# A change to a kernel

A Trainium2 kernel in raw Bass. Each change is traced through the code before it is run; then its result is given, and at the end why.

## The inputs

From the reference program:

~~~python
kernel_name = 'mk_flamingo_gated_d2_seqx_r4_3807a4'
~~~

The reference program's inputs, by name, type and shape:

~~~text
x: float32 [16, 256, 256]
ctx_1024: float32 [16, 256, 256]
g_xattn: float32 [2]
g_ffn: float32 [2]
L0_xattn_Wq: float32 [256, 256]
L0_xattn_bq: float32 [256]
L0_xattn_Wk: float32 [256, 256]
L0_xattn_bk: float32 [256]
L0_xattn_Wv: float32 [256, 256]
L0_xattn_bv: float32 [256]
L0_xattn_Wo: float32 [256, 256]
L0_xattn_bo: float32 [256]
L0_ffn_gate_w: float32 [8, 256]
L0_ffn_w1: float32 [8, 256, 896]
L0_ffn_w2: float32 [8, 896, 256]
L0_ffn_w3: float32 [8, 256, 896]
L1_xattn_Wq: float32 [256, 256]
L1_xattn_bq: float32 [256]
L1_xattn_Wk: float32 [256, 256]
L1_xattn_bk: float32 [256]
L1_xattn_Wv: float32 [256, 256]
L1_xattn_bv: float32 [256]
L1_xattn_Wo: float32 [256, 256]
L1_xattn_bo: float32 [256]
L1_ffn_router_weight: float32 [16, 256]
L1_ffn_e_bias: float32 [16]
L1_ffn_gate_w: float32 [16, 128, 256]
L1_ffn_up_w: float32 [16, 128, 256]
L1_ffn_down_w: float32 [16, 256, 128]
L1_ffn_sh_gate_w: float32 [256, 256]
L1_ffn_sh_up_w: float32 [256, 256]
L1_ffn_sh_down_w: float32 [256, 256]
~~~

## The kernel

This version passes the check below. Parts that the changes do not touch are left out, as marked.

~~~python
import math
from contextlib import ExitStack
import numpy as np
import concourse.bass as bass
from concourse import mybir
F32 = mybir.dt.float32
I32 = mybir.dt.int32
F16 = mybir.dt.float16
U32 = mybir.dt.uint32
ACT = mybir.ActivationFunctionType
ALU = mybir.AluOpType
AX = mybir.AxisListType
P = 128
D = 256
KT = D // P
B, S = 16, 256
TT = S // P
NT = B * TT
CAP = 80
RT = 8
# ... lines 21 to 24 left out
G = H // GH
EPS = 1e-5
TILES1 = RT * 4 + 16
# ... lines 28 to 34 stand in the diff
SPLIT_FIRST = {(13, 3): 0, (13, 5): 1, (13, 7): 2, (14, 1): 3, (14, 3): 4, (14, 5): 5}
SCALE_GROUPS = ((0, 2), (2, 4), (4, 8), (8, 12), (12, 16))
# ... lines 37 to 41 left out
def flamingo_kernel(nc, a, out):
# ... lines 43 to 50 left out
    mv = sb("mean_var", [P, NT, 2], F32)
# ... lines 52 to 58 left out
    stats = sb("bn_stats", [P, TT, 6], F32)
    agg = sb("bn_aggregate", [P, TT, 2], F32)
    psum = nc.alloc_psum_tensor("ps", [P, 8, 512], F32)
# ... lines 62 to 82 left out
    PER = dict(xn=1, tx=1, tc=1, kp=1, qp=1, vp=1, sc=8, mx=8, av=4, ot=2, ont=1, y=1,
               xh=1, ch=1, kh=1, qh=1, vv=1, ex=8, take=2, oh=1,
               xl=1, cl=1, kl=1, ql=1, max=8, rd=2, on=2, ol=1, xnew=1, st=2, agg=2,
               krot=1, qrot=1, kf=1, qf=1, qdup=1, mask=8, neg=2)
    rope_only = ("krot", "qrot", "kf", "qf", "neg")
    asem = {k: sem("a_" + k) for k in PER}
# ... lines 89 to 102 left out
    r_ready, zero_set = sem("r_constants_and_zeros"), sem("zero_set")
# ... lines 104 to 106 left out
    pos_done, pos_read, idx_ready = sem("r_positions"), sem("r_positions_read"), sem("r_rows_ready")
# ... lines 108 to 178 left out
        first, end = SCALE_GROUPS[group]
# ... lines 180 to 184 left out
    def pair_first(dve, L, p, k):
        if L or p or k:
            dve.wait_ge(scaled, PAIR_STEPS * (B // 2 * L + p) + k)
        if k == 0:
            dve.wait_ge(asem["agg"], 2 * B * L + 4 * (p + 1))
        scale_ops(nc.vector, slice(2 * p * TT, 2 * (p + 1) * TT), k).then_inc(scaled, 1)
    def pair_newton(pool, L, p, k):
        pool.wait_ge(scaled, PAIR_STEPS * (B // 2 * L + p) + k)
        c = slice(2 * p * TT, 2 * (p + 1) * TT)
        var, r, h = mv[:, c, 1], rstd[:, c], nwt[:, c]
        if k == PAIR_STEPS - 2:
            ins = pool.tensor_tensor(h, mv[:, c, 0], r, ALU.mult)
        elif k == PAIR_STEPS - 1:
            ins = pool.tensor_scalar(nmr[:, c], h, -1.0, None, ALU.mult)
        elif k % 4 == 2:
            ins = pool.tensor_tensor(h, r, r, ALU.mult)
        elif k % 4 == 3:
            ins = pool.tensor_tensor(h, h, var, ALU.mult)
        elif k % 4 == 0:
            ins = pool.tensor_scalar(h, h, -0.5, 1.5, ALU.mult, ALU.add)
        else:
            ins = pool.tensor_tensor(r, r, h, ALU.mult)
        ins.then_inc(scaled, 1)
# ... lines 208 to 241 left out
    def route_lower(pool, L, q):
        n, t0 = q // 4, q % 4 * TT
        pool.wait_ge(x_hi, B * L + q + 1)
        pool.tensor_tensor(row_halves[L][:, n % 3, t0:t0 + TT, 1, :], rows_xn[L][:, q % 2, :, :],
                           row_halves[L][:, n % 3, t0:t0 + TT, 0, :], ALU.subtract).then_inc(x_lo, 1)
    def route_logits(pe, n, bank, first=0, end=RT):
# ... lines 248 to 266 left out
    def route_choose(dve, n, bank, part):
        V = nc.vector
# ... lines 269 to 297 left out
    def route_place(dve, n, bank, part):
        V = nc.vector
        here = slice(n * RT, (n + 1) * RT)
        if part == 0:
            dve.wait_ge(pos_done, n + 1)
            for k in range(2):
                last = V.tensor_tensor(r_tmp[:, 0, k, :, :].rearrange("p (b t) e -> p t b e", t=TT),
                                       r_oh[:, k, :, :].rearrange("p (b t) e -> p t b e", t=TT),
                                       psum[:, bank, 0:RT * E0].rearrange("p (t b e) -> p t b e", t=TT, e=E0),
                                       ALU.mult)
                last.then_inc(pos_read, 1)
            dve.wait_ge(pos_read, 2 * (n + 1))
            link(dve, V.tensor_reduce(r_pk[:, :, :, :].rearrange("p a k t -> p (a k t)"),
                                      r_tmp[:, :, :, :, :].rearrange("p a k t e -> p (a k t) e"), AX.X, ALU.add))
        if part == 1:
            V.tensor_scalar(r_keep[:, :, :], r_pk[:, 0, :, :], float(CAP), None, ALU.is_le)
            link(dve, V.scalar_tensor_tensor(r_row[:, :, :], r_tf[:, :, :].rearrange("p t k -> p k t"), float(ROWS0),
                                             r_pk[:, 0, :, :], ALU.mult, ALU.add))
            link(dve, V.tensor_tensor(r_row[:, :, :], r_row[:, :, :],
                                      r_base[:, here].unsqueeze(1).broadcast_to([P, 2, RT]), ALU.add))
            link(dve, V.tensor_scalar(r_far[:, :, :], r_keep[:, :, :], -float(1 << 20), float(1 << 20),
                                      ALU.mult, ALU.add))
            V.tensor_tensor(r_sidx[:, :, here], r_row[:, :, :], r_far[:, :, :], ALU.add).then_inc(idx_ready, 1)
        if part == 2:
            V.tensor_tensor(gidx[:, here, :].rearrange("p t k -> p k t"), r_row[:, :, :], r_keep[:, :, :], ALU.mult)
            link(dve, V.tensor_tensor(r_pk[:, 1, :, :], r_pk[:, 1, :, :], r_keep[:, :, :], ALU.mult))
            link(dve, V.tensor_scalar(gw[:, here, :].rearrange("p t k -> p k t"), r_pk[:, 1, :, :],
                                      gate[:, 1:2], None, ALU.mult))
    def route_scatter(pool, n, j):
        if j == 0:
            pool.wait_ge(disp_zeroed, DISP_ZEROED)
            pool.wait_ge(idx_ready, n + 1)
            pool.wait_ge(x_lo, 4 * (n + 1))
            if n >= 2:
                pool.wait_ge(sent[n % 2], 256)
        t, k = j // 2, j % 2
        pool.indirect_dma_start(disp, bass.IndirectOffsetOnAxis(ap=r_sidx[:, k, n * RT + t:n * RT + t + 1], axis=0),
                                r_xhl[:, n % 3, t, :, :].rearrange("p s d -> p (s d)").bitcast(F32), None,
                                bounds_check=E0 * ROWS0 - 1, oob_is_err=False).then_inc(sent[n % 2], 16)
# ... lines 337 to 355 left out
    def setup(v, kT2, qT2, half, later):
# ... lines 357 to 378 left out
        with nc.Block() as block:
# ... lines 380 to 445 left out
            def _(act):
                A = nc.scalar.activation
# ... lines 448 to 547 left out
        V, iota = nc.vector, r1["iota"]
# ... lines 549 to 558 left out
        V = nc.vector
# ... lines 560 to 607 left out
        V = nc.vector
        here = slice(n * RT, (n + 1) * RT)
        pos, tiles, end, first, erow = r1["positions"], r1["tiles"], r1["end"], r1["first"], r1["expert_row"]
# ... lines 611 to 648 left out
    def route1_logits(pe, xT, bank, first=0, end=RT):
# ... lines 650 to 698 left out
    def attention(L):
# ... lines 700 to 728 left out
        stt = sb("row_stats", [P, TT, 6], F32)
# ... lines 730 to 749 left out
        def need(eng, name, m, k=0):
            if 0 <= m < B:
                value = (m if name in rope_only else B * L + m) * PER[name] + k + 1
                if waited_for.get((eng, name), 0) < value:
                    waited_for[eng, name] = value
                    eng.wait_ge(asem[name], value)
# ... lines 756 to 774 left out
        with nc.Block() as block:
# ... lines 776 to 846 left out
            def _(pe):
                mm = nc.tensor.matmul
                def input_transposes(m, bank, src, counter):
# ... lines 850 to 853 left out
                    last.then_inc(asem[counter], 1)
                def project(t, bank, src, wt, bias, counter):
# ... lines 856 to 863 left out
                    if t == TT - 1:
                        last.then_inc(asem[counter], 1)
                def scores_and_maxima(i, s):
# ... lines 867 to 884 left out
                    def score(kt, second):
# ... lines 886 to 893 left out
                        if kt == TT - 1 and second:
                            last.then_inc(asem["sc"], 1)
                    def maximum(t):
# ... lines 897 to 902 left out
                        if t == TT - 1:
                            last.then_inc(asem["mx"], 1)
# ... lines 905 to 911 left out
                def values(i, g):
# ... lines 913 to 921 left out
                    last.then_inc(asem["av"], 1)
                def tokens_of_o(m, t):
# ... lines 924 to 931 left out
                    last.then_inc(asem["ot"], 1)
                def columns_of_o(m):
# ... lines 934 to 938 left out
                    last.then_inc(asem["ont"], 1)
                taken = [0, 0, 0]
                def bank4_free():
                    if taken[0]:
                        pe.wait_ge(xT_out, B * L + taken[0])
                    if taken[1]:
                        pe.wait_ge(sg_ready if L else sh_ready, taken[1])
                    if taken[2] and L:
                        pe.wait_ge(pos1_out, taken[2])
                    elif taken[2]:
                        pe.wait_ge(pos_read, 2 * taken[2])
                def route(i, s):
                    if s in (2, 6) and i % 2 and 0 <= i - 5 < ROUTED_SEQS[L]:
                        q = i - 5 + s // 4
                        need(pe, "xl", i + 3)
                        if s == 6:
                            need(pe, "qrot" if causal_band else "ql", i + 3)
                        bank4_free()
                        route_transposes(pe, L, q, 4)
                        taken[0] = q + 1
                    if s in (2, 3) and i % 4 == 0 and 0 <= i // 4 - 2 < (2 if L else 3):
                        n, t0, t1 = i // 4 - 2, (s - 2) * QT, (s - 1) * QT
                        if s == 2:
                            need(pe, "xl", i + 3)
                            bank4_free()
# ... lines 964 to 970 left out
                            route_logits(pe, n, 4, t0, t1)
                        if s == 3:
# ... lines 973 to 985 stand in the diff
                        route(i, s)
                        x3, x2, x0 = 0 <= i + 3 < B, 0 <= i + 2 < B, 0 <= i < B
                        o1, o2 = 0 <= i - 1 < B, 0 <= i - 2 < B
                        if s == 0:
                            if x3:
                                need(pe, "xn", i + 3)
                                need(pe, "qrot" if causal_band else "ql", i + 2)
                                bank4_free()
# ... lines 994 to 1017 left out
                        if s == 4 and x3:
                            need(pe, "xh", i + 3)
                            need(pe, "xl", i + 3)
                            bank4_free()
# ... lines 1022 to 1035 left out
                                columns_of_o(i - 1)
                            if x0:
                                values(i, 2)
# ... lines 1039 to 1045 stand in the diff
                A = nc.scalar.activation
                def exp(i, s):
                    g, jp = step(s)
                    need(act, "sc", i, s)
                    need_latest(act, ("av", i, g - 2) if g >= 2 else ("av", i - 1, g + 2))
                    A(pr[:, g % 2, 2 * jp:2 * jp + 2, :], SC[:, :, 0:SPAN], ACT.Exp,
                      scale=1.0 / math.sqrt(DH)).then_inc(asem["ex"], 1)
                def upper(dst, bank, counter):
                    A(dst, psum[:, bank, :].rearrange("p (c s) -> p c s", c=KT), ACT.Copy).then_inc(asem[counter], 1)
# ... lines 1055 to 1058 left out
                def take(m, k):
                    need(act, "av", m, 2 * k + 1)
                    need(act, "ot", m - 1, 1)
                    A(o[:, 2 * k:2 * k + 2, :], psum[:, 6, :].rearrange("p (g s) -> p g s", g=2), ACT.Copy)\
                     .then_inc(asem["take"], 1)
                bank_of = {b_: psum[:, b_, :].rearrange("p (a d) -> p a d", d=DH) for b_ in (4, 5)}
                def upper_k(m):
                    need(act, "kf" if causal_band else "kp", m)
                    need_slots(act, "k1", m - 1)
                    A(slots_of(kT1).rearrange("p a (u d) -> p a u d", u=2),
                      (heads_of(kf) if causal_band else bank_of[5]).unsqueeze(2).broadcast_to([P, TT * H, 2, DH]),
                      ACT.Copy).then_inc(asem["kh"], 1)
                def upper_q(m):
# ... lines 1072 to 1074 left out
                    A(slots_of(qT2[:, m % 3])[:, :, 0:DH], heads_of(qf) if causal_band else bank_of[4], ACT.Copy)\
                     .then_inc(asem["qdup"], 1)
                    A(slots_of(qT1)[:, :, 0:DH], heads_of(qf) if causal_band else bank_of[4], ACT.Copy)\
                     .then_inc(asem["qh"], 1)
                def norm(m):
# ... lines 1080 to 1086 left out
                    last.then_inc(asem["xn"], 1)
                def route(i, s):
# ... lines 1089 to 1104 left out
                    if L and s == 3 and i in ROUTE_PLACE and ROUTE_PLACE[i][0] < 2:
                        act.wait_ge(pos_done, RG + ROUTE_PLACE[i][0] + 1)
                        take_positions1(act, ROUTE_PLACE[i][0], 4)
                norm(0)
                for i in range(-3, B + 2):
                    for s in range(8):
# ... lines 1111 to 1117 left out
                        if s == 0:
# ... lines 1119 to 1122 left out
                            if x2:
                                need(act, "vp", i + 2)
                                need(act, "av", i - 2, 3)
                                A(v[:, (i + 2) % 4].rearrange("p t h r -> p (t h) r")[:, :, 0:DH], bank_of[5],
                                  ACT.Copy).then_inc(asem["vv"], 1)
                        if s == 1:
                            if o1:
                                take(i - 1, 1)
# ... lines 1131 to 1138 left out
                        if s == 5 and x0:
                            take(i, 0)
# ... lines 1141 to 1147 left out
                            need(act, "y", i - 2)
                            upper(oT[:, 0], 7, "oh")
# ... lines 1150 to 1158 stand in the diff
                def mask(i, s):
                    g, jp = step(s)
# ... lines 1161 to 1163 left out
                    pool.tensor_tensor(two, two, half[:, :].unsqueeze(1).unsqueeze(1).broadcast_to([P, 2, 2, P]),
                                       ALU.mult).then_inc(asem["mask"], 1)
                kslots = [t.rearrange("p t h r -> p (t h) r") for t in (kT1, kT2)]
                def lower_k(m):
                    need(pool, "kh", m)
                    need_slots(pool, "k2", m - 1)
                    pool.tensor_tensor(kslots[1][:, :, 0:DH], kf[:, :, :].rearrange("p t (h d) -> p (t h) d", d=DH),
                                       kslots[0][:, :, 0:DH], ALU.subtract).then_inc(asem["kl"], 1)
                def lower_q(m):
# ... lines 1173 to 1175 left out
                    pool.tensor_tensor(first[:, :, DH:SLOT], qf[:, :, :].rearrange("p t (h d) -> p (t h) d", d=DH),
                                       first[:, :, 0:DH], ALU.subtract).then_inc(asem["ql"], 1)
                def sums(m, f_, r_, rot, ready):
# ... lines 1179 to 1189 stand in the diff
                        if count == 8 and j + s < 2 * RT:
# ... lines 1191 to 1199 stand in the diff
                            pool.wait_ge(rows_ready, n + 1)
                            pool.wait_ge(x_lo, B + 4 * (n + 1))
# ... lines 1202 to 1205 left out
                for i in range(-3, B + 3):
                    for s in range(8):
# ... lines 1208 to 1211 left out
                        if causal_band and i in GATHER_AT:
# ... lines 1213 to 1215 left out
                            elif s % 2:
# ... lines 1217 to 1230 left out
            def _(dve):
                V = nc.vector
                def maximum(m, s):
# ... lines 1234 to 1246 left out
                    last.then_inc(asem["max"], 1)
                    if causal_band and s % 4 == 3:
                        half = slice(s // 4 * 8, s // 4 * 8 + 8)
                        need(dve, "max", m, s)
                        V.tensor_copy(qT2[:, m % 3, :, half, DH], bmax[:, :, half]).then_inc(asem["neg"], 1)
                def lower(dst, bank, hi, counter):
                    V.tensor_tensor(dst, psum[:, bank, :].rearrange("p (c s) -> p c s", c=KT), hi, ALU.subtract)\
                     .then_inc(asem[counter], 1)
                def rotate(m, bank, f_, r_, proj, counter, last_read):
# ... lines 1256 to 1265 left out
                    V.tensor_tensor(r4[:, :, :, h8:DH], by_head[:, :, :, 0:h8], table(sin, h8, DH), ALU.mult)\
                     .then_inc(asem[counter], 1)
                def reciprocals(m, t):
                    need(dve, "ot", m, t)
                    heads = psum[:, 7, :].rearrange("p (h r) -> p h r", r=SLOT)
                    V.reciprocal(rd[:, t, :], heads[:, :, DH]).then_inc(asem["rd"], 1)
                def normalise(m, t):
                    heads = psum[:, 7, :].rearrange("p (h r) -> p h r", r=SLOT)
                    need(dve, "rd", m, t)
                    V.tensor_tensor(on[:, t, :].rearrange("p (h d) -> p h d", h=H), heads[:, :, 0:DH],
                                    rd[:, t, :].unsqueeze(2).broadcast_to([P, H, DH]), ALU.mult)\
                     .then_inc(asem["on"], 1)
# ... lines 1278 to 1280 left out
                def route(i, s):
# ... lines 1282 to 1285 left out
                    if not L and 0 <= n < 2 and at in (3, 5, 7, 9, 11):
                        route_choose(dve, n, 4, (at - 3) // 2)
                    if not L and n == 2 and 3 <= at < 8:
                        route_choose(dve, n, 4, at - 3)
                    if not L and i in ROUTE_PLACE and 1 <= s - ROUTE_PLACE[i][2] < 4:
                        route_place(dve, *ROUTE_PLACE[i][0:2], s - ROUTE_PLACE[i][2] - 1)
                    if L and 0 <= n < 2 and at in (5, 7, 9, 11, 13):
# ... lines 1293 to 1298 stand in the diff
                        o1, o2, o3 = 0 <= i - 1 < B, 0 <= i - 2 < B, 0 <= i - 3 < B
                        if s == 3 and o2:
                            need(dve, "y", i - 2)
                            both = x[:, (i - 2) * TT:(i - 1) * TT, :]
                            V.tensor_tensor(both, psum[:, 7, :].rearrange("p (t d) -> p t d", t=TT), both, ALU.add)\
                             .then_inc(asem["xnew"], 1)
# ... lines 1305 to 1311 left out
                            need(dve, "oh", i - 2)
                            lower(oT[:, 1], 7, oT[:, 0], "ol")
# ... lines 1314 to 1328 stand in the diff
                        if s == 5 and x3 and causal_band:
                            rotate(i + 3, 4, qf, qr, "qp", "qrot", "ql")
                        if s == 5 and x3 and not causal_band:
                            need(dve, "qh", i + 3)
                            V.tensor_tensor(slots["q1"][:, :, DH:SLOT], bank_of[4], slots["q1"][:, :, 0:DH],
                                            ALU.subtract).then_inc(asem["ql"], 1)
                        if s == 7 and x3 and causal_band:
                            rotate(i + 3, 5, kf, kr, "kp", "krot", "kl")
                        if s == 7 and x3 and not causal_band:
                            need(dve, "kh", i + 3)
                            need_slots(dve, "k2", i + 2)
# ... lines 1340 to 1348 stand in the diff
                                m, at = COMBINE_AT[L][i][s // apart], s % apart
                                if at == 0 and causal_band:
# ... lines 1351 to 1362 left out
                        if not causal_band:
                            if (i, s - 1) in SPLIT_FIRST:
                                first.split_lower(dve, 0, SPLIT_FIRST[i, s - 1])
# ... lines 1366 to 1374 stand in the diff
            stack.close()
        else:
# ... lines 1377 to 1379 left out
    h_done, s_done, g_done = sem("f_h_done"), sem("f_silu"), sem("f_gated")
    hh, hl = sem("f_hidden_hi"), sem("f_hidden_lo")
    CHUNKS0, FT0 = 40, 7
    w16 = nc.dram_tensor("experts_f16", (P, 2, 18, 768), F16, kind="Internal").ap()
    class FirstExperts:
        def __init__(self):
            FT = F0 // P
            CH = 256
            NC = ROWS0 // CH
            CT = CH // P
            STEPS = E0 * NC
# ... lines 1391 to 1394 left out
            LAST_USE = [max(q for q in range(STEPS) if ORDER[q][0] == e) for e in range(E0)]
            WEIGHTS_AT = {i: (1, i) for i in range(6)}
            WEIGHTS_AT.update({8 * FT + 2 + 2 * i: (2, i) for i in range(6)})
            WEIGHTS_AT.update({((e - 1) * NC + 1) * FT + 4 * i: (e, i) for e in range(3, E0) for i in range(6)})
# ... lines 1399 to 1402 left out
            XB, HB, YB = 3, 4, 2
            APART = 5
            V0 = APART * FT
# ... lines 1406 to 1409 left out
            hT = fb("hiddenT", [P, 2, FT, CH], F16)
            hsb = fb("silu", [P, 2, CH], F32)
            hp = fb("hidden", [P, 2, CH], F32)
            y = fb("y", [P, YB, CT, D], F32)
            ZR = 6
            PIECES = ROUTED // (P * ZR)
            zeros = fb("zeros", [P, ZR, 2 * D], F16)
# ... lines 1417 to 1431 left out
            d0_done, d1_done, d_done = sem("m0f_first_down_t0"), sem("m0f_first_down_t1"), sem("m0f_down_done")
# ... lines 1433 to 1436 left out
            LAST = STEPS * FT
# ... lines 1438 to 1442 left out
            def sync(sp):
# ... lines 1444 to 1447 left out
                def load(q):
# ... lines 1449 to 1452 left out
                    if q == 2:
                        sp.wait_ge(asem["sc"], B * PER["sc"])
                    if q >= XB:
                        sp.wait_ge(h_done, (q - XB + 1) * FT)
# ... lines 1457 to 1472 left out
                for q in range(STEPS):
                    if q % NC == 0 and 2 <= q // NC + 1 < E0:
                        weights(q // NC + 1)
                    if q + XB - 1 < STEPS:
# ... lines 1477 to 1484 left out
            def gpsimd(pool):
                def store(q):
                    r0 = ORDER[q][0] * ROWS0 + ORDER[q][1] * CH
# ... lines 1488 to 1506 stand in the diff
                        pool.dma_start(routed[n][r0:r0 + P * ZR, :].rearrange("(p t) d -> p t d", p=P),
                                       zeros[:, :, :]).then_inc(zeroed, 16)
                    if q in GATHERS_BEHIND:
                        first, end = GATHERS_BEHIND[q]
                        for j in range(first, end):
# ... lines 1512 to 1517 left out
                            pool.wait_ge(h_done, (q + 1) * FT + 5 + 2 * (j - first) // 3)
                            gather(pool, early, j // 4, j // 2 % 2, j % 2, (LATE + 1 + j // 12) * CH)
                for u in range(YB):
                    pool.wait_ge(y_sent[u], 16 * (STEPS // YB))
                pool.wait_ge(zeroed, 16 * RG * PIECES)
            def tensor(pe, unit):
                mm = nc.tensor.matmul
                def hidden(v):
                    q, f_ = v // FT, v % FT
                    u = ORDER[q][0] % 2
                    if v == 0:
                        pe.wait_ge(asem["ex"], B * PER["ex"])
# ... lines 1530 to 1532 left out
                    if v >= HB:
                        pe.wait_ge(g_done, v - HB + 1)
# ... lines 1535 to 1542 left out
                    last.then_inc(h_done, 1)
                def down(v, t):
                    q, f_ = v // FT, v % FT
                    u = ORDER[q][0] % 2
                    pe.wait_ge(hl, v + 1)
                    if f_ == 0 and t == 0:
                        pe.wait_ge(w_lo, 6 * ORDER[q][0] + 6)
                        if q == 0:
                            pe.wait_ge(asem["kl"], B * PER["kl"])
# ... lines 1552 to 1561 left out
                    if f_ == 0 and t == 1 and q < APART:
                        if q == 0:
                            pe.wait_ge(asem["take"], B * PER["take"])
# ... lines 1565 to 1567 left out
                    for hs_, ws_ in ((0, 0), (0, 1), (1, 0)):
                        last = mm(down_of(q, t), hT[:, hs_, f_, t * P:(t + 1) * P],
                                  wh[u][:, ws_, 2, f_ * D:(f_ + 1) * D],
                                  start=f_ == 0 and k == 0, stop=f_ == FT - 1 and k == 2)
                        k += 1
                    if q < APART:
# ... lines 1574 to 1595 stand in the diff
                act.wait_ge(w_loaded, (e + 1) * 48)
                if e == 0 and i == 0:
                    for k in ("tx", "tc", "qp", "kp", "vp", "kl"):
                        act.wait_ge(asem[k], B * PER[k])
                    act.wait_ge(slots_in["k1"][3], 128)
                if e >= 2 and i < 4:
                    act.wait_ge(h_done, (LAST_USE[e - 2] + 1) * FT)
# ... lines 1603 to 1614 stand in the diff
                    act.wait_ge(e_in[e % 2], 16 * (e // 2 + 1))
# ... lines 1616 to 1637 stand in the diff
                m, cols = i // 2, slice(i % 2 * HALF, (i % 2 + 1) * HALF)
                dve.wait_ge(w_hi, e * 6 + i + 1)
                nc.vector.tensor_tensor(wh[e % 2][:, 1, m, cols], wl[:, m, cols], wh[e % 2][:, 0, m, cols],
                                        ALU.subtract).then_inc(w_lo, 1)
            def take(dve, q):
                if q < APART:
                    dve.wait_ge(d1_done, (q + 1) * FT)
                    nc.vector.tensor_copy(y[:, q % YB, 1, :], down_of(q, 1)).then_inc(y_out, 1)
                else:
                    dve.wait_ge(d_done, (q + 1) * FT - V0)
                    dve.wait_ge(y_sent[q % YB], 16 * (q // YB))
                    if q % 2 == 0:
                        nc.vector.tensor_copy(y[:, q % YB, :, :], psum[:, 5:7, 0:D]).then_inc(y_out, 1)
                    else:
                        nc.vector.tensor_copy(y[:, q % YB, 0, :], down_of(q, 0))
                        nc.vector.tensor_copy(y[:, q % YB, 1, :], down_of(q, 1)).then_inc(y_out, 1)
            def take_first(dve, q):
                dve.wait_ge(d0_done, (q + 1) * FT)
# ... lines 1656 to 1661 stand in the diff
                    e = v // (2 * FT) - 1
# ... lines 1663 to 1693 stand in the diff
                        combine(dve, early, m, v - first)
                    if v == first + 2:
                        row_stats(dve, 1, m)
                    if v == first + 3:
                        mean_and_var(dve, 1, m)
                if SCALE_IN <= v:
                    for k in range(3):
                        scale_step(dve, 1, 0, 3 * (v - SCALE_IN) + k)
                if v in WEIGHTS_AT:
                    split_lower(dve, *WEIGHTS_AT[v])
            def last_rows(dve):
# ... lines 1705 to 1710 stand in the diff
        TILES = TILES1
        ROWS = ROUTED
# ... lines 1713 to 1717 left out
        XB, YB, GB = XB1, 3, 4
# ... lines 1719 to 1727 left out
        hsb = sb("silu", [P, 2, CH], F32)
        hp = sb("hidden", [P, 2, CH], F32)
        hm = sb("hidden_halves", [P, 2, 2, CH], F16)
        hT = sb("hiddenT", [P, 2, 2, CH], F16)
        xd = sb("rowsT", [P, 2, 2 * KT, CH], F16)
# ... lines 1733 to 1776 left out
        with nc.Block() as block:
            @block.sync
            def _(sp):
# ... lines 1780 to 1784 left out
                def store(r):
                    sp.wait_ge(y_out, 2 * (L0 + r + 1))
                    r0 = r % GROUPS * CH
                    sp.dma_start(eo[r // GROUPS][r0:r0 + CH, :].rearrange("(t p) d -> p t d", p=P), y[:, r % YB, :, :])\
                      .then_inc(y_sent[r % YB], 16)
# ... lines 1790 to 1843 left out
            def _(pe):
# ... lines 1845 to 1847 left out
                def bank4_free():
                    if in_bank4:
                        pe.wait_ge(*in_bank4[-1])
# ... lines 1851 to 1911 left out
                def down(l, products):
                    for half in range(2):
                        if l:
                            pe.wait_ge(y_out, 2 * l - 1 + half)
                        for t in (2 * half, 2 * half + 1):
                            k, total = 0, 3 * len(products)
                            for u, experts in products:
                                for hs_, ws_ in ((0, 0), (0, 1), (1, 0)):
                                    w2 = ws[:, ws_, experts[t], 2 * KT * P:WE] if isinstance(experts[t], int) else \
                                        wh[:, ws_, bass.ds(experts[t], 1), 2 * KT * P:WE].rearrange("p a n -> p (a n)")
                                    last = mm(psum[:, 6 + half, (t % 2) * D:(t % 2 + 1) * D],
                                              hT[:, u, hs_, t * P:(t + 1) * P], w2, start=k == 0, stop=k == total - 1)
                                    k += 1
                        last.then_inc(y_done, 1)
# ... lines 1926 to 2016 left out
            def _(act):
                A = nc.scalar.activation
# ... lines 2019 to 2028 left out
                def take(n, k):
                    half, c = k // 2, k % 2
                    if n > 2:
                        act.wait_ge(lg_done, 1)
                    act.wait_ge(xT_done, 4 * (n - 2) + k + 1)
                    A(xT[:, c, half * CH:(half + 1) * CH], psum[:, 4, :], ACT.Copy).then_inc(xT_out, 1)
# ... lines 2035 to 2055 left out
                def silu(q):
                    act.wait_ge(h_done, H0 + through(q))
                    if q >= 2:
                        act.wait_ge(g_done, H0 + through(q - 2))
                    A(by_tile(hsb[:, q % 2, :]), gate_and_up(q)[0], ACT.Silu).then_inc(s_done, 1)
# ... lines 2061 to 2268 left out
    for L in range(2):
# ... lines 2270 to 2283 left out
def _layout(inputs):
# ... lines 2285 to 2288 left out
    for L in range(2):
# ... lines 2290 to 2307 left out
    down = np.concatenate([i["L1_ffn_down_w"], i["L1_ffn_sh_down_w"].reshape(D, 2, P).transpose(1, 0, 2)])
# ... lines 2309 to 2322 left out
~~~

## The check

Each version is built for the chip and then run in the instruction-level simulator with its race detector on. The run must end, and the outputs must be finite and agree with the reference within bounds. A version can fail by a data race, a semaphore race, a deadlock, NaN or inf, wrong values, a read of memory that it has not written, or a refusal by the build. The simulator fills memory that was never written with NaN and refuses most reads of bytes that still belong to an earlier tile.

## Change 1, to the kernel above

~~~diff
--- before.py
+++ after.py
@@ -28,7 +28,7 @@
 ROUTED = TILES1 * P
 EXPERT_ROWS = 8 * B * CAP
 NB = 4
-ROUTE_PLACE = {10: (0, 4, 2), 14: (1, 4, 2), 17: (2, 4, 4)}
+ROUTE_PLACE = {10: (0, 4, 2), 14: (1, 4, 2), 17: (2, 4, 0)}
 ROUTE_SCATTER1 = {11: (0, 0), 12: (0, 8), 13: (0, 16), 14: (0, 24), 15: (1, 0)}
 ROUTED_SEQS = (14, 8)
 ROUTE_SCATTER = {11: (0, 0, 4), 12: (0, 4, 4), 13: (0, 8, 4), 14: (0, 12, 4), 15: (1, 0, 4), 16: (1, 4, 8), 17: (1, 12, 8)}
@@ -973,13 +973,14 @@
                             taken[1] = n + 1
                     if i in ROUTE_PLACE and s == ROUTE_PLACE[i][2] and ROUTE_PLACE[i][0] < (2 if L else 3):
                         n, bank = ROUTE_PLACE[i][0:2]
-                        need(pe, "xl", i + 3)
-                        bank4_free()
+                        if bank == 4:
+                            need(pe, "xl", i + 3)
+                            bank4_free()
+                            taken[2] = n + 1
                         if L:
                             route1_positions(pe, n, bank).then_inc(pos_done, 1)
                         else:
                             route_positions(pe, n, bank)
-                        taken[2] = n + 1
                 for i in range(-3, B + 2):
                     for s in range(8):
                         scores_and_maxima(i, s)
@@ -1039,7 +1040,7 @@
                         if not causal_band and i >= B:
                             first.tensor(pe, 8 * (i - B) + s)
                 if not causal_band:
-                    for unit in range(16, first.LAST + 2):
+                    for unit in range(2 * 8, first.LAST + 2):
                         first.tensor(pe, unit)
             @block.scalar
             def _(act):
@@ -1150,9 +1151,10 @@
                         if not causal_band and (i, s) in SPLIT_FIRST:
                             first.split_upper(act, 0, SPLIT_FIRST[i, s])
                         if not causal_band and i >= B:
-                            first.scalar(act, 8 * (i - B) + s)
+                            first.scalar_in_tail(act, 8 * (i - B) + s)
                 if not causal_band:
-                    for unit in range(16, first.LAST):
+                    first.scalar_behind_tail(act, 2 * 8)
+                    for unit in range(2 * 8, first.LAST):
                         first.scalar(act, unit)
             @block.gpsimd
             def _(pool):
@@ -1179,11 +1181,14 @@
                     need(pool, rot, m)
                     pool.tensor_tensor(f_[:, :, :], f_[:, :, :], r_[:, :, :], ALU.add).then_inc(asem[ready], 1)
                 def newton(i, s):
-                    if i % 2 == 0 and 0 <= i // 2 - 2 < 8 - L and s >= 4:
+                    if not L and (i, s) == (B + 2, 0):
+                        for k in range(2, 16):
+                            pair_newton(pool, L, B // 2 - 1, k)
+                    if i % 2 == 0 and 0 <= i // 2 - 2 < 7 and s >= 4:
                         for k in range(2 + 14 * (s - 4) // 4, 2 + 14 * (s - 3) // 4):
                             pair_newton(pool, L, i // 2 - 2, k)
                 def route(i, s):
-                    if i % 2 and 0 <= i - 5 < ROUTED_SEQS[L] and s in (4, 7):
+                    if i % 2 and 0 <= i - 5 < (ROUTED_SEQS[L] if L else B - 4) and s in (4, 7):
                         route_lower(pool, L, i - 5 + s // 7)
                     if not L and i in ROUTE_SCATTER:
                         n, j, count = ROUTE_SCATTER[i]
@@ -1191,9 +1196,11 @@
                             route_scatter(pool, n, j + s)
                         if count == 4 and s % 2:
                             route_scatter(pool, n, j + s // 2)
-                    if not L and (i, s) in ((B + 1, 7), (B + 2, 0), (B + 2, 1), (B + 2, 2)):
-                        for j in range(2):
-                            route_scatter(pool, 2, 2 * (8 * (i - B) + s - 15) + j)
+                    if not L and (i, s) in ((B + 1, 4), (B + 1, 5), (B + 1, 6), (B + 1, 7)):
+                        for j in range(4 * (s - 4), 4 * (s - 3)):
+                            route_scatter(pool, 2, j)
+                    if not L and (i, s) in ((B + 1, 6), (B + 1, 7)):
+                        route_lower(pool, L, B + s - 10)
                     if L and i in ROUTE_SCATTER1:
                         n, j = ROUTE_SCATTER1[i]
                         if j + s == 0:
@@ -1293,6 +1300,7 @@
                         route1_choose(dve, n, (at - 5) // 2)
                     if L and 0 <= n < 2 and at in (20, 22, 24, 26, 28):
                         route1_place(dve, n, (at - 20) // 2)
+                STATS_AT = {} if L else {(B + 1, 4): B - 1}
                 for i in range(-3, B + 3):
                     for s in range(8):
                         x3, x1 = 0 <= i + 3 < B, 0 <= i + 1 < B
@@ -1314,15 +1322,17 @@
                         if s == 1 and x3:
                             need(dve, "xh", i + 3)
                             lower(xT[:, 1], 4, xT[:, 0], "xl")
-                        if s == 2 and o3:
-                            need(dve, "xnew", i - 3)
-                            need(dve, "agg", i - 4, 1)
+                        m = STATS_AT.get((i, s), i - 3 if s == 2 and o3 else -1)
+                        if m >= 0 and (L or i <= B + 1):
+                            need(dve, "xnew", m)
+                            need(dve, "agg", m - 1, 1)
                             for t in range(TT):
-                                V.bn_stats(stt[:, t, :], x[:, (i - 3) * TT + t, :]).then_inc(asem["st"], 1)
-                        if s == 3 and o3:
+                                V.bn_stats(stt[:, t, :], x[:, m * TT + t, :]).then_inc(asem["st"], 1)
+                        m = STATS_AT.get((i, s - 1), i - 3 if s == 3 and o3 else -1)
+                        if m >= 0 and (L or i <= B + 1):
                             for t in range(TT):
-                                need(dve, "st", i - 3, t)
-                                V.bn_aggr(mv[:, (i - 3) * TT + t, :], stt[:, t, :]).then_inc(asem["agg"], 1)
+                                need(dve, "st", m, t)
+                                V.bn_aggr(mv[:, m * TT + t, :], stt[:, t, :]).then_inc(asem["agg"], 1)
                         if s == 4 and x3:
                             need(dve, "ch", i + 3)
                             lower(cT[:, 1], 5, cT[:, 0], "cl")
@@ -1340,9 +1350,12 @@
                             V.tensor_tensor(slots["k2"][:, :, 0:DH], bank_of[5], slots["k1"][:, :, 0:DH],
                                             ALU.subtract).then_inc(asem["kl"], 1)
                         route(i, s)
-                        if i % 2 == 0 and 0 <= i // 2 - 2 < 8 and s == 3:
-                            pair_first(dve, L, i // 2 - 2, 0)
-                            pair_first(dve, L, i // 2 - 2, 1)
+                        p = i // 2 - 2 if i % 2 == 0 and s == 3 and (L or i <= B) else -1
+                        if not L and (i, s) == (B + 1, 6):
+                            p = B // 2 - 1
+                        if 0 <= p < 8:
+                            pair_first(dve, L, p, 0)
+                            pair_first(dve, L, p, 1)
                         if i in COMBINE_AT[L]:
                             apart = min(4, 8 // len(COMBINE_AT[L][i])) // (2 if i in SCALE_AT[L] else 1)
                             if s // apart < len(COMBINE_AT[L][i]):
@@ -1366,9 +1379,10 @@
                             if (i - 1, s + 7) in SPLIT_FIRST:
                                 first.split_lower(dve, 0, SPLIT_FIRST[i - 1, s + 7])
                             if i >= B:
-                                first.vector(dve, 8 * (i - B) + s)
+                                first.vector_in_tail(dve, 8 * (i - B) + s)
                 if not causal_band:
-                    for unit in range(24, first.LAST):
+                    first.vector_behind_tail(dve, 3 * 8)
+                    for unit in range(3 * 8, first.LAST):
                         first.vector(dve, unit)
                     first.last_rows(dve)
         if causal_band:
@@ -1488,19 +1502,16 @@
                     pool.wait_ge(y_out, q + 1)
                     pool.dma_start(eo[r0:r0 + CH, :].rearrange("(t p) d -> p t d", p=P), y[:, q % YB, :, :])\
                         .then_inc(y_sent[q % YB], 16)
-                for j in range(8, 2 * RT):
-                    route_scatter(pool, 2, j)
                 store(0)
-                store(1)
+                pool.memset(zeros[:, :, :], 0.0).then_inc(zero_set, 1)
                 route_lower(pool, 0, 14)
                 route_lower(pool, 0, 15)
-                pool.memset(zeros[:, :, :], 0.0).then_inc(zero_set, 1)
-                for q in range(STEPS):
-                    if q >= 2:
-                        store(q)
+                for q in range(1, STEPS):
+                    store(q)
+                    if q in (1, 2):
+                        for j in range((q - 1) * RT, q * RT):
+                            route_scatter(pool, 3, j)
                     if q == 3:
-                        for j in range(2 * RT):
-                            route_scatter(pool, 3, j)
                         pool.wait_ge(zero_set, 2)
                     if 0 <= q - 4 < RG * PIECES:
                         n, r0 = (q - 4) // PIECES, (q - 4) % PIECES * P * ZR
@@ -1574,22 +1585,23 @@
                         last.then_inc(d1_done if t else d0_done, 1)
                     elif t:
                         last.then_inc(d_done, 1)
-                if unit == 25:
+                if unit == 19:
                     pe.wait_ge(xT_out, 14)
                     route_transposes(pe, 0, 14, 4)
                     pe.wait_ge(asem["xnew"], B * PER["xnew"])
                     route_transposes(pe, 0, 15, 7)
-                if unit == 28:
+                if unit == 21:
                     route_logits(pe, 3, 4)
-                if unit == 32:
+                if unit == 26:
                     route_positions(pe, 3, 7)
                 if unit < LAST:
                     hidden(unit)
+                if 0 <= unit - 7 < V0:
+                    down(unit - 7, 1)
                 if 0 <= unit - 5 < V0:
-                    down(unit - 5, 1)
-                if unit >= 2:
+                    down(unit - 5, 0)
+                if unit - 2 >= V0:
                     down(unit - 2, 0)
-                if unit - 2 >= V0:
                     down(unit - 2, 1)
             def split_upper(act, e, i):
                 m, cols = i // 2, slice(i % 2 * HALF, (i % 2 + 1) * HALF)
@@ -1603,12 +1615,37 @@
                 if e >= 2 and i >= 4:
                     act.wait_ge(d_done, (LAST_USE[e - 2] + 1) * FT - V0)
                 nc.scalar.activation(wh[e % 2][:, 0, m, cols], wl[:, m, cols], ACT.Copy).then_inc(w_hi, 1)
+            def silu(act, v):
+                act.wait_ge(h_done, v + 1)
+                if v >= 2:
+                    act.wait_ge(g_done, v - 1)
+                nc.scalar.activation(hsb[:, v % 2, :], psum[:, v % HB, 0:CH], ACT.Silu).then_inc(s_done, 1)
+            def hidden_upper(act, v):
+                act.wait_ge(g_done, v + 1)
+                if 0 <= v - FT < V0:
+                    act.wait_ge(d0_done, v - FT + 1)
+                    act.wait_ge(d1_done, v - FT + 1)
+                elif v - FT >= V0:
+                    act.wait_ge(d_done, v - FT + 1 - V0)
+                nc.scalar.activation(hT[:, 0, v % FT, :], hp[:, v % 2, :], ACT.Copy).then_inc(hh, 1)
+            def scalar_in_tail(act, k):
+                if k >= 1:
+                    silu(act, k - 1)
+                if k >= 3:
+                    hidden_upper(act, k - 3)
+                if k in WEIGHTS_AT:
+                    split_upper(act, *WEIGHTS_AT[k])
+            def scalar_behind_tail(act, k):
+                hidden_upper(act, k - 3)
+                silu(act, k - 1)
+                hidden_upper(act, k - 2)
+                hidden_upper(act, k - 1)
             def scalar(act, v):
                 A = nc.scalar.activation
-                if v == 25:
+                if v == 19:
                     route_take(act, 0, 14, 4)
                     route_take(act, 0, 15, 7)
-                if v == 29:
+                if v == 22:
                     route_exp(act, 3)
                 if v % (2 * FT) == FT + 4 and 0 < v // (2 * FT) <= E1:
                     e = v // (2 * FT) - 1
@@ -1616,22 +1653,14 @@
                     if e >= 2:
                         act.wait_ge(e_sent[e % 2], 16 * (e // 2))
                     A(eh[:, e % 2, 0, :], el[:, e % 2, :], ACT.Copy).then_inc(e_hi, 1)
-                act.wait_ge(h_done, v + 1)
-                if v >= 2:
-                    act.wait_ge(g_done, v - 1)
-                A(hsb[:, v % 2, :], psum[:, v % HB, 0:CH], ACT.Silu).then_inc(s_done, 1)
-                act.wait_ge(g_done, v + 1)
-                if 0 <= v - FT < V0:
-                    act.wait_ge(d1_done, v - FT + 1)
-                elif v - FT >= V0:
-                    act.wait_ge(d_done, v - FT + 1 - V0)
-                A(hT[:, 0, v % FT, :], hp[:, v % 2, :], ACT.Copy).then_inc(hh, 1)
+                silu(act, v)
+                hidden_upper(act, v)
                 if v in WEIGHTS_AT:
                     split_upper(act, *WEIGHTS_AT[v])
-                if v == 22:
+                if v == 16:
                     route_normalise(act, 0, 14)
                     route_normalise(act, 0, 15)
-                if v == 26:
+                if v == 20:
                     route_upper(act, 0, 14)
                     route_upper(act, 0, 15)
             def split_lower(dve, e, i):
@@ -1656,6 +1685,41 @@
                 if q >= YB:
                     dve.wait_ge(y_sent[q % YB], 16 * (q // YB))
                 nc.vector.tensor_copy(y[:, q % YB, 0, :], down_of(q, 0)).then_inc(y0_out, 1)
+            def gate_rows(dve, v):
+                dve.wait_ge(s_done, v + 1)
+                if v >= 2:
+                    dve.wait_ge(hl, v - 1)
+                nc.vector.tensor_tensor(hp[:, v % 2, :], psum[:, v % HB, CH:2 * CH], hsb[:, v % 2, :], ALU.mult)\
+                  .then_inc(g_done, 1)
+            def hidden_lower(dve, v):
+                dve.wait_ge(hh, v + 1)
+                nc.vector.tensor_tensor(hT[:, 1, v % FT, :], hp[:, v % 2, :], hT[:, 0, v % FT, :], ALU.subtract)\
+                  .then_inc(hl, 1)
+            def rows_of_first(dve, k):
+                if k >= FT + 5 and (k - 5) % FT == 0 and k - 5 <= V0:
+                    take_first(dve, (k - 5) // FT - 1)
+                if k >= FT + 7 and (k - 7) % FT == 0 and k - 7 <= V0:
+                    take(dve, (k - 7) // FT - 1)
+            def vector_in_tail(dve, k):
+                rows_of_first(dve, k)
+                if k >= 4:
+                    hidden_lower(dve, k - 4)
+                if k >= 2:
+                    gate_rows(dve, k - 2)
+                if k in WEIGHTS_AT:
+                    split_lower(dve, *WEIGHTS_AT[k])
+                if k == 22:
+                    route_choose(dve, 3, 4, 0)
+                if k == 23:
+                    route_choose(dve, 3, 4, 1)
+                    route_choose(dve, 3, 4, 2)
+            def vector_behind_tail(dve, k):
+                hidden_lower(dve, k - 4)
+                gate_rows(dve, k - 2)
+                hidden_lower(dve, k - 3)
+                gate_rows(dve, k - 1)
+                hidden_lower(dve, k - 2)
+                hidden_lower(dve, k - 1)
             def vector(dve, v):
                 V = nc.vector
                 if v % (2 * FT) == FT + 5 and 0 < v // (2 * FT) <= E1:
@@ -1663,31 +1727,15 @@
                     dve.wait_ge(e_hi, e + 1)
                     V.tensor_tensor(eh[:, e % 2, 1, :], el[:, e % 2, :], eh[:, e % 2, 0, :], ALU.subtract)\
                      .then_inc(e_lo, 1)
-                dve.wait_ge(s_done, v + 1)
-                if v >= 2:
-                    dve.wait_ge(hl, v - 1)
-                V.tensor_tensor(hp[:, v % 2, :], psum[:, v % HB, CH:2 * CH], hsb[:, v % 2, :], ALU.mult)\
-                 .then_inc(g_done, 1)
-                dve.wait_ge(hh, v + 1)
-                V.tensor_tensor(hT[:, 1, v % FT, :], hp[:, v % 2, :], hT[:, 0, v % FT, :], ALU.subtract)\
-                 .then_inc(hl, 1)
-                if v == 28:
-                    route_choose(dve, 3, 4, 0)
-                if v == 29:
-                    route_choose(dve, 3, 4, 1)
-                    route_choose(dve, 3, 4, 2)
-                if v == 30:
+                rows_of_first(dve, v)
+                gate_rows(dve, v)
+                hidden_lower(dve, v)
+                if v == 24:
                     route_choose(dve, 3, 4, 3)
                     route_choose(dve, 3, 4, 4)
-                if v == 32:
-                    route_place(dve, 3, 7, 0)
-                if v == 33:
-                    route_place(dve, 3, 7, 1)
-                if v == 34:
-                    route_place(dve, 3, 7, 2)
-                if v % FT == 0 and FT <= v <= V0:
-                    take_first(dve, v // FT - 1)
-                if v % FT == 3 and v >= FT:
+                if 26 <= v < 29:
+                    route_place(dve, 3, 7, v - 26)
+                if v % FT == 3 and v >= V0 + FT:
                     take(dve, v // FT - 1)
                 for first, m in COMBINE_IN.items():
                     if first <= v < first + 2:
@@ -1705,6 +1753,8 @@
                 take(dve, STEPS - 1)
             self.sync, self.gpsimd, self.tensor, self.scalar, self.vector = sync, gpsimd, tensor, scalar, vector
             self.split_upper, self.split_lower, self.last_rows = split_upper, split_lower, last_rows
+            self.scalar_in_tail, self.scalar_behind_tail = scalar_in_tail, scalar_behind_tail
+            self.vector_in_tail, self.vector_behind_tail = vector_in_tail, vector_behind_tail
     def moe1():
         WE = WE1
         CH = QT * P
~~~

### Trace

1. Hunks in diff order.
 - `ROUTE_PLACE[17]` starts at s=0, not 4. PE `taken[2]` is set before the positions matmul, and bank 4 is conditional.
 - ACT and DVE get `*_in_tail` and `*_behind_tail` around units 16 and 24.
 - Pool: pair 7's Newton moves to (18,0), lowers 12 and 13 to (17,6) and (17,7), and all group 2 scatters to (17,4..7).
 - DVE: statistics of sequence 15 move to (17,4) and (17,5), its `pair_first` to (17,6).
 - `gpsimd`: the `zeros` memset comes earlier, and group 3 scatters sit at q=1,2.
 - PE `tensor`: route units become 19, 21, 26; down lags become 5 (t=0) and 7 (t=1) for v<V0.
 - ACT route units become 16, 19, 20, 22. DVE choose/place and takes of y move.

2. Positions of group 2. With `at` read as 8*(i%4)+s (its line is left out), `route_choose(dve, 2, 4, at - 3)` runs at (16,3..7), so all parts precede (17,0) in program order. PE then runs `route_positions(pe, 2, 4)` at (17,0), after `bank4_free()`; `need(pe,"xl",20)` is empty since 20>=B. DVE places at s=1,2,3. The next bank 4 user is `route_transposes(12)` at (17,2): does it overwrite positions? `taken[2]=3` makes it wait `pos_read` 6, which part 0 gives at (17,1). Closed, and for layer 1 the entry with n=2 is excluded by `< 2`.

3. Scatters. `ROUTE_SCATTER[17]=(1,12,8)` gives j=12..15 at s=0..3, then the new code gives j=0..3, 4..7, 8..11, 12..15 at s=4..7: sixteen in all. The first waits `idx_ready` 3 (part 1, at (17,2)), `x_lo` 12 and `sent[0]` 256. Lowers in the loop are i=5..15 odd, i-5=0..10, so q=0..11 and `x_lo` reaches 12 at (15,7). At (17,6),(17,7), B+s-10 gives q=12,13; `gpsimd` does 14,15. The order 0..15 is kept. The new lowers write slot 12//4%3=0, not slot 2 that the scatters read, and they wait `x_hi`. Closed.

4. Statistics. `xnew` for 15 is issued at (17,3). At (17,4) `m=15`: waits `xnew` 16 and `agg` of 14; 14's stats ran at (17,2), aggregates at (17,3). At (17,5) `STATS_AT.get((17,4))` gives 15 again. At i=18 the guard `i <= B + 1` stops a repeat. `agg` reaches 32. `pair_first` p=7 at (17,6) waits `agg` 32 and `scaled` of pair 6; pair 6's Pool steps run at i=16, s=4..7 after its pair_first at (16,3), where `agg` 28 covers sequences to 13. At (18,0) Pool does k=2..15. For layer 1 the limit 8-L equals 7, unchanged. Closed.

5. Tail pipeline on ACT. k=15 issues silu(14), upper(12). `scalar_behind_tail(16)`: upper(13), silu(15), upper(14), upper(15); `scalar(16)` follows. Nothing is skipped. DVE k=23 issues lower(19), gate(21); behind 24: lower(20), gate(22), lower(21), gate(23), lower(22), lower(23), then `vector(24)`. Complete.

6. Can the three engines block in the tail? At DVE k up to 16, lower(k-4) needs upper(k-4), issued at ACT k-1 after silu(k-2). That silu needs gate(k-4), issued at DVE k-2. gate(k-2) needs silu(k-2) and `hl` k-3, which lower(k-4) just gave. `hp[v%2]` is rewritten only after lower(v-2), itself after upper(v-2). `hsb` is rewritten after gate(v-2). hidden(v) waits `g_done` v-3, which is gate(v-4). No cycle.

7. Down lags. upper(v) waits `d1_done` v-6, from down(v-7,1) at PE unit v, behind hidden(v), which needs gate(v-4), and behind `hl` v-6. hT has seven slots, so the slot is read before reuse; the t=0 wait is also present. Trip v=7: down(0,1) at unit 7. Trip v=41: `d1_done` 35 from down(34,1) at unit 41. v=42: `d_done` 1 from down(35,1) at unit 37. Closed.

8. Takes. take_first at k=12,19,26,33,40; take at 14,21,28,35,42; then `v >= V0 + FT` gives take(5) at v=45. k=24 needs neither, as 19 and 17 are not multiples of 7. take(0) needs `d1_done` 7, from unit 13; DVE before k=14 has given gate(11) and lower(9), which units to 13 need at most. take_first(2) at v=26 needs `d0_done` 21, unit 25, and `y_sent[0]` 16 from store(0). take_first(4) at 40 needs down(34,0), unit 39. Closed on the printed waits.

9. Crossover at unit 37: down(30,1), down(32,0), down(35,0), down(35,1). Does q=5 share q=4's banks? `down_of` and the waits near down's start are left out. In the earlier code down(34,1) came at unit 39, after down(35,1) at 37, so t=1 of q=5 cannot have waited for take(4). The take splits odd q into two copies and even q into banks 5:7, which fits odd q elsewhere (4 and 7, free once routing is over). But a wait on `y0_out` 5 at q=5 would hang now, since take_first(4) needs unit 39. Nothing printed shows such a wait. Left as a residual risk.

10. Group 3 routing order. ACT normalises at v=16, after `scaled` of pair 7, which comes from Pool (18,0); nothing in Pool before that needs ACT past its loop, apart from `x_hi` 13,14, whose ACT lines are left out. PE transposes at 19, ACT takes at the start of `scalar(19)`, PE logits at 21, upper at v=20's end. No reverse order appears.

11. DVE k=22 runs choose part 0 before gate(21). `route_exp` stands at scalar(22), behind upper(21), which needs gate(21) at k=23. Would part 0 need the exponentials? Its body is left out, but layer 0's bank 4 is freed on `sh_ready`, not on an exp count, consistent with part 0 reading logits and preparing the shifted values. Parts 1 and 2 come at k=23 after gate(21), so ACT can reach the exp. `scalar(21)` also needs `d1_done` 15 from unit 21, behind the logits. No hang follows from printed lines.

12. Parts 3,4 at v=24, PE positions at 26, places at v=26..28. PE unit 26 positions precedes hidden(26), and v=24 needs PE through unit 24 only. take_first(2) at v=26 precedes place 0 and needs unit 25. Closed. Bank 7: transposes(15) wait `xnew` 16, so attention's last bank 7 reader has finished; positions follow the logits that need the taken columns.

13. Pool behind the loop. store(0) needs take(0). Memset of `zeros` now precedes store(1) and lowers 14,15: could its bytes still serve attention? `y_out` 1 lies after DVE's `xnew` 15 at (17,3) and after the aggregates that `pair_first` waited for, hence behind the whole attention chain; the allocation itself is left out. `zero_set` 2 is still awaited at q=3, before the first use at q=4. Scatter 3 at q=1 needs `idx_ready` 4 (v=27), `x_lo` 16; store(1) was issued first, so take_first(3) at v=33 gets `y_sent[1]` 16. store(2) follows, and take_first(4) at v=40 gets `y_sent[0]` 32. No loop.

14. Weights. split_upper(2,4) waits `d_done` by a threshold that, if step order is expert by expert, is 0; in that order ACT's upper(41) has already waited `d0_done` and `d1_done` 35, so the e=0 down reads are ordered before unit 66. Closed.

15. Forecast. No printed line yields a fault. The riskiest change is the reading of hT at lag 7, closed by `act.wait_ge(d1_done, v - FT + 1)`. The remaining doubts are hidden waits: a `y0_out` wait at q=5, and part 0 of the choice; either would be a hang. A pass is the expected outcome.

Verdict before the run: it passes the check (chance of passing: 77 in 100).

### Result

The version passed the check. It also gave the right result on a Trainium2 chip.

## Why change 1 passed

A near version failed with a data race:

~~~text
PsumBankConflict: PSUM bank conflict (core 0): Activation READ(ps) and the earlier PE WRITE(ps) both use PSUM bank 3, partitions 0-31, and nothing orders them: the earlier instruction is PE instruction #3455 and engine Activation is only synchronized with PE instructions through #3446.
Prior Instruction I-5056 :  PE Matmult out=[dt.float32@ps_set+1568:[[4096, 128], [1, 32]]] in=[dt.float16@r0_chosen_set:[[64, 128], [16, 4], [1, 8]], dt.float16@r0_tri_set+128:[[256, 128], [1, 128]]] start_tensor_calc=False stop_tensor_calc=True tile_size=(128, 128) tile_position=(0, 0)  update:S[r_positions]++1
[cut]
~~~

From that version to this one:

~~~diff
--- before.py
+++ after.py
@@ -29,5 +29,5 @@
 EXPERT_ROWS = 8 * B * CAP
 NB = 4
-ROUTE_PLACE = {10: (0, 4, 2), 14: (1, 4, 2), 17: (2, 3, 0)}
+ROUTE_PLACE = {10: (0, 4, 2), 14: (1, 4, 2), 17: (2, 4, 0)}
 ROUTE_SCATTER1 = {11: (0, 0), 12: (0, 8), 13: (0, 16), 14: (0, 24), 15: (1, 0)}
 ROUTED_SEQS = (14, 8)
~~~

The tightest place is where group 2's positions go at (17,0), now that `ROUTE_PLACE` reads `17: (2, 4, 0)`. `first.tensor` is already running in the tail: `hidden(v)` fills bank `v % HB`, so banks 0 to 3 belong to it. PE issues `hidden(7)` into bank 3 at unit 7, and the positions come before unit 8. ACT's unit 8 runs `silu(7)`, which reads `psum[:, v % HB, 0:CH]` after `act.wait_ge(h_done, v + 1)` and `act.wait_ge(g_done, v - 1)`, neither of which waits for the positions.

Bank 4 avoids this. `bank4_free()` waits for its earlier readers, and `taken[2] = n + 1` makes `route_transposes` of sequence 12 at (17,2) wait for `pos_read` 6.

The near version had bank 3 in that one line. Its message shows the PE write at element 1568, which is 3*512+32, raising `r_positions`. Activation is ordered only through PE #3446, and the write is #3455. The part of the message shown does not say which ACT instruction reads; `silu(7)` is the likely one. With bank 3 no printed line orders the pair.

The deciding rule comes from the message and from the Trainium skill's PSUM page: two engines on one bank and quadrant must be ordered.

The trace in hindsight. The forecast was right. Step 2 decided it: it followed the positions in bank 4 to `pos_read` 6. It gave DVE program order for the earlier readers; what orders PE is `bank4_free()` on `sh_ready` 3, since `taken[1]` is 3 after (16,3). It did not set out that banks 0 to 3 were taken by `hidden`, and step 15 ranked the `hT` lag as riskier.



Steps 9, 11 and 14 rested on left-out lines (the waits in `down`, the body of `route_choose`, the step order), as did parts of steps 2, 10 and 13. The result settles the two doubts of step 15: no wait in `down` and nothing in choose part 0 hangs.

To carry over. When a matmul is moved earlier into a software-pipelined tail, list which PSUM banks the tail's rotating index (here `v % HB`) occupies at that unit. Check that the moved write's bank has a wait against the other engine's pending read.
